# A change to a kernel

A Trainium2 kernel in raw Bass for eight cores. Each change is traced through the code before it is run; then its result is given, and at the end why.

## The inputs

The reference program's inputs, by name, type and shape, before any split over the cores:

~~~text
x: float32 [8, 64, 256]
ctx_768: float32 [8, 1601, 192]
L0_xattn_Wq: float32 [256, 1024]
L0_xattn_Wk: float32 [192, 1024]
L0_xattn_Wv: float32 [192, 1024]
L0_xattn_Wo: float32 [1024, 256]
L0_xattn_bo: float32 [256]
L0_attn_norm_w: float32 [256]
L0_attn_x_proj_w: float32 [144, 256]
L0_attn_dt_proj_w: float32 [256, 16]
L0_attn_dt_proj_b: float32 [256]
L0_attn_A_log: float32 [256, 64]
L0_attn_D: float32 [256]
L0_attn_out_proj_w: float32 [256, 256]
L0_ffn_weight: float32 [256, 256]
L0_ffn_bias: float32 [256]
~~~

## The kernel

This version passes the check below. Parts that the changes do not touch are left out, as marked.

~~~python
from contextlib import ExitStack
import numpy as np
import concourse.bass as bass
import concourse.mybir as mybir
F32 = mybir.dt.float32
F32R = mybir.dt.float32r
I32 = mybir.dt.int32
ALU = mybir.AluOpType
ACT = mybir.ActivationFunctionType
AX = mybir.AxisListType
P = 128
NCORES = 8
NQ, DM = 64, 256
NK, DC = 1601, 192
HEADS, DH = 16, 64
INNER = HEADS * DH
PAIRS = INNER // P
# ... lines 18 to 22 left out
KT = -(-NK // P)
KLAST = NK - (KT - 1) * P
NKP = NK + NK % 2
NG = 4
GROUPS = [(-(-KT * g // NG), -(-KT * (g + 1) // NG) - -(-KT * g // NG)) for g in range(NG)]
CHUNKS = [(k * P, min(n * P, NK - k * P)) for k, n in GROUPS]
RH, RW = DC + 2, 2 * DC + 2
PARTS = [(0, 32), (32, 32)]
NP = len(PARTS)
LAST = NP - 1
TILES = HEADS * NQ // P
TILE_PART = [p for p, (_, n) in enumerate(PARTS) for _ in range(HEADS * n // P)]
FIRST_TILE = [HEADS * q0 // P for q0, _ in PARTS]
LAST_TILE = [HEADS * (q0 + n) // P - 1 for q0, n in PARTS]
HEADS_IN = [P // n for _, n in PARTS]
RUNS = []
for part, (_, tokens_in) in enumerate(PARTS):
    if RUNS and RUNS[-1][2] == tokens_in:
        RUNS[-1] = (RUNS[-1][0], RUNS[-1][1] + 1, tokens_in)
    else:
        RUNS.append((part, 1, tokens_in))
# ... lines 44 to 48 left out
QGROUPS = HEADS // 4
EARLY_Q = -(-HEADS_IN[0] // 4)
Q_BATCHES = [(0, EARLY_Q), (EARLY_Q, EARLY_Q + 1), (EARLY_Q + 1, QGROUPS)]
WARM_UP = 11
PT_BUFS = 4
def tile_groups_needed(t):
    p = TILE_PART[t]
    return -(-HEADS_IN[p] * (t - FIRST_TILE[p] + 1) // 4)
SLOTS = TILES + 3
# ... lines 58 to 69 stand in the diff
              "dta": [4, 4, 5, 6, 7, 8, 0, 0], "dtx": [4],
              "u": [4, 4, 5, 7, 7, 8, 9, 9],
              "decay": [4, 5, 6, 7, 8, 9, 0, 0],
              "scan": [5, 6, 7, 8, 9, 10, 11, 12],
              "gate": [6, 7, 10, 11, 12, 13, 12, 13],
# ... lines 75 to 81 stand in the diff
REDUCE_ON_DVE = [[i for i in order if p == LAST and i in (6, 7)] for p, order in enumerate(REDUCE_ORDER)]
# ... lines 83 to 89 stand in the diff
def misc_turns():
# ... lines 91 to 102 stand in the diff
        for p, name, _ in at_step(step):
            if name == "project" and p < LAST:
                turns.append((name, p))
    return turns
MISC_TURNS = misc_turns()
def dta_on_act(p, i):
    return p == LAST and i in (6, 7)
def dta_on_dve(p, i):
    return p == LAST and i == 0
# ... lines 112 to 120 stand in the diff
def key_rows(kt):
    return P if kt < KT - 1 else KLAST
def build_program():
    nc = bass.Bass("TRN2", target_bir_lowering=False)
    def din(name, shape):
        return nc.dram_tensor(name, shape, F32, kind="ExternalInput").ap()
    x_d = din("x", [NQ, DM])
    ctx_d, ctxT_d = din("ctx", [NK, DC]), din("ctxT", [P + 2 * DT, NK])
    wq_d, wk_d = din("wq", [QGROUPS, P, 2, 256]), din("wk", [QGROUPS, P, 2, 256])
    wv_d, wo_d = din("wv", [DC, INNER]), din("wo", [P, PAIRS, DM])
    bo_d, fb_d = din("bo", [DM]), din("ffn_b", [DM])
    cols_d, negA_d = din("cols", [P, 6]), din("a_log", [P, 2, STATE])
    xp_dt_d, xpT_d = din("xp_dt", [RANK, DM]), din("xpT", [P, 2, 2 * STATE])
    dtwT_d, opT_d, fw_d = din("dtwT", [RANK, DM]), din("opT", [P, 2, DM]), din("ffn_w", [P, 2, DM])
    out_d = nc.dram_tensor("out", [NQ, DM], F32, kind="ExternalOutput").ap()
    bc_scratch = nc.dram_tensor("bc_scratch", [P * NQ], F32, kind="Internal").ap()
    es = ExitStack()
    def sb(name, shape, dt=F32):
        return es.enter_context(nc.sbuf_tensor(name, shape, dt))
    def sem(name):
        return es.enter_context(nc.semaphore(name))
# ... lines 142 to 145 left out
    wo, wo_sum, wo_mean = sb("wo_s", [P, PAIRS, DM]), sb("wo_sum", [P, PAIRS]), sb("wo_mean", [P, PAIRS])
    opT, opc, op_mean = sb("opT_s", [P, 2, DM]), sb("op_centered", [P, 2, DM]), sb("op_mean", [P, 2])
    xpT, WdtT, wdT = (sb(n, s) for n, s in (("xpT_s", [P, 2, 2 * STATE]), ("WdtT", [P, 2, DM]), ("wdT", [P, 2, DM])))
    negA, cols = sb("negA", [P, 2, STATE]), sb("cols_s", [P, 6])
    norm_c, dtb_c, D_c = cols[:, 0:2], cols[:, 2:4], cols[:, 4:6]
    bias_r, bo_r = sb("bias_r", [NQ, DM]), sb("bo_r", [NQ, DM])
    fw = sb("fw", [P, 2 * DM])
    fw_scale, fw_inv = sb("fw_scale", [P, 2 * DM // FP6_BLOCK]), sb("fw_inv", [P, 2 * DM // FP6_BLOCK])
    x0, xT0 = sb("x0", [NQ, DM]), sb("xT0", [P, 2, NQ])
    xb, xbT = sb("xb", [NQ, DM]), sb("xbT", [P, 2, NQ])
# ... lines 156 to 159 left out
    rows = sb("rows", [P, KT, RW], F32R)
    cmax, nmax = sb("cmax", [P, 2, NG]), sb("nmax", [P, 2])
    prob = sb("prob", [P, NK])
    ptH = [sb(f"ptH{i}", [P, 4, P], F32R) for i in range(PT_BUFS)]
    ptL = [sb(f"ptL{i}", [P, 4, P], F32R) for i in range(PT_BUFS)]
    oraw = sb("oraw", [P, RW])
    rinv, olow, osb = sb("rinv", [P, 1]), sb("olow", [P, DC]), sb("osb", [P, DC])
    oT = sb("oT", [P, 2, P])
    ao = sb("ao", [P, PAIRS, NQ])
# ... lines 169 to 179 left out
    dtx = [sb("dtx" + i, [P, 2, n]) for i, n in per_part]
    wsq = [sb("wsq" + i, [P, n]) for i, n in per_part]
    dsum = sb("dsum", [P, 2, PARTS[LAST][1]])
# ... lines 183 to 186 left out
    decay_buf = [sb(f"decay{k}", [P, swords[k]]) for k in range(2)]
# ... lines 188 to 194 left out
    bcr = [(ct[:].bitcast(F32) if p == LAST else bcr_buf)[:, 0:2 * STATE * n].rearrange("p (w s q) -> p w s q", w=2, s=STATE)
           for p, (_, n) in enumerate(PARTS)]
    HW = DM // 2
# ... lines 198 to 210 left out
    qd = bcr_buf[:, KT * DC:KT * DC + INNER].rearrange("p (m c) -> p m c", m=PAIRS)
    xp_dt, dtwT = (bcr_buf[0:RANK, KT * DC + INNER + DM * k:KT * DC + INNER + DM * k + DM] for k in range(2))
    fw_tmp = [decay_buf[1][:, 2048 + 2 * DM * i:2048 + 2 * DM * (i + 1)] for i in range(4)]
    bank = [es.enter_context(nc.psum_tensor(f"bank{i}", [P, 512], F32)) for i in range(8)]
    o_bank, misc = bank[6], bank[7]
    Q_BANK, QP_BANK = [bank[4], bank[5], bank[4]], [bank[6 + j % 2] for j in range(QGROUPS)]
    bc_ps = [(bank[0] if p == LAST else misc)[:, 0:n] for p, (_, n) in enumerate(PARTS)]
    z_ps = [(bank[1] if p == LAST else misc)[:, n:3 * n].rearrange("p (h q) -> p h q", h=2) for p, (_, n) in enumerate(PARTS)]
    ms_ps = [(bank[7] if p == LAST else misc)[:, 3 * n:4 * n] for p, (_, n) in enumerate(PARTS)]
    red_ps = [[bank[h + 2 * (p < LAST)][:, 0:256] for h in range(2)] for p in range(NP)]
    c_ps, out_ps, var_ps, fT_ps = bank[4], bank[5], bank[6], bank[2]
# ... lines 222 to 224 left out
    s_ct = [sem(f"ctx_columns_loaded{c}") for c in range(NG)]
    s_raw = [sem(f"ctx_rows_loaded{g}") for g in range(NG)]
# ... lines 227 to 237 left out
    s_wmean, s_woc, s_opc = sem("weight_means"), sem("wo_centered_ready"), sem("out_proj_centered_ready")
    s_xbc, s_xbt = sem("residual_centered"), sem("residual_transposed")
    s_scores, s_nmax, s_exp = sem("scores_summed"), sem("negmax"), sem("exp_done")
# ... lines 241 to 260 left out
    def wait(eng, s, value):
        if value > 0:
            eng.wait_ge(s, value)
# ... lines 264 to 268 left out
        def sync():
            eng.wait_ge(s, count[0])
# ... lines 271 to 274 left out
    def chunk(p, i):
        h, g = i % 2, i // 2
        return h, g, slice(g * NS[p], (g + 1) * NS[p])
    def tokens(p):
        return slice(PARTS[p][0], PARTS[p][0] + PARTS[p][1])
    def dta_done(p, i):
        if dta_on_dve(p, i):
            return s_dtaD, chunks_done(dta_on_dve, p, i, True)
        return s_dtaP, chunks_done(dta_on_pool, p, i, True)
    def u_done(p, i):
        on = u_on_dve(p, i)
        return (s_uD if on else s_uP), chunks_done(u_on_dve, p, i, on)
    def gate_done(p, i):
        on = gate_on_dve(p, i)
        return (s_gD if on else s_gP), chunks_done(gate_on_dve, p, i, on)
    def pt_of(t, g):
# ... lines 291 to 296 stand in the diff
    ACT_STATES = [act_states[2 * i:2 * i + 2] if i < 5 else act_states[10:] for i in range(6)]
    def decay_done(p, i):
        if dta_on_act(p, i):
            return s_dAx, act_states.index(NS[p] * i + NS[p] - 1) + 1
        return s_dA, sum(not dta_on_act(pp, ii) for pp in range(p + 1) for ii in range(NCH[pp] if pp < p else i + 1))
    def misc_turn(name, k):
        return MISC_TURNS.index((name, k))
    def qprime_columns(q, j, run):
        p0, count, n = run
# ... lines 306 to 314 left out
    def spread(v, p):
        return v.unsqueeze(1).broadcast_to([P, 2, PARTS[p][1]])
    QUANT_OPS = 13
    def quantize_op(eng, k, src, v, b, c2, d, scale, inv, out, factor=None):
        n = scale.shape[1]
        blocks = [P, n, FP6_BLOCK]
        c1 = out
        if k == 0:
            return eng.tensor_reduce(scale, by_block(src), AX.X, ALU.max, apply_absolute_value=True)
        if k == 1:
            return eng.tensor_scalar(scale, scale, 1.0 / FP6_MAX / 8, SCALE_FLOOR / 8, ALU.mult, ALU.max)
        if k == 2:
            return eng.reciprocal(inv, scale)
        if k == 3:
            return eng.tensor_tensor(by_block(v), by_block(src), inv.unsqueeze(2).broadcast_to(blocks), ALU.mult)
        if k == 4:
            return eng.tensor_tensor(b.bitcast(I32), v.bitcast(I32), exp_bits[:].broadcast_to([P, n * FP6_BLOCK]),
# ... lines 332 to 340 left out
        if k == 9:
            return eng.tensor_tensor(d, d, c1, ALU.subtract)
        if k == 10:
            return eng.tensor_tensor(b, b, c2, ALU.subtract)
        if k == 11:
            return eng.tensor_tensor(d, d, b, ALU.min)
        if factor is None:
            return eng.tensor_tensor(by_block(out), by_block(d), scale.unsqueeze(2).broadcast_to(blocks), ALU.mult)
        return eng.scalar_tensor_tensor(by_block(out), by_block(d), factor, scale.unsqueeze(2).broadcast_to(blocks),
                                        ALU.mult, ALU.mult)
    with es, nc.Block() as block:
        @block.sync
        def _(sp_):
# ... lines 354 to 361 left out
            def load_rows(g):
                k0, n = GROUPS[g]
                full = n if k0 + n < KT else n - 1
                src = ctx_d[k0 * P:(k0 + full) * P, :].rearrange("(k p) d -> p k d", k=full)
                sp_.dma_start(raw[:, k0:k0 + full, :], src).then_inc(s_raw[g], 16)
# ... lines 367 to 370 left out
            for c in range(NG):
# ... lines 372 to 374 left out
            for g in range(NG):
                load_rows(g)
            sp_.dma_start(wo[:], wo_d).then_inc(s_wo, 16)
# ... lines 378 to 386 left out
            for p, (q0, n) in enumerate(PARTS):
                sp_.wait_ge(s_bc, p + 1)
                mine = bc_scratch[P * q0:P * (q0 + n)]
                sp_.dma_start(mine.rearrange("(s q) -> s q", q=n), bc[p][:]).then_inc(s_bcst, 16)
                sp_.wait_ge(s_rowL, NG)
                sp_.wait_ge(s_qp, QGROUPS)
                sp_.wait_ge(s_wdt_mm, 1)
                if p == LAST:
                    sp_.wait_ge(s_scores, NG * TILES)
# ... lines 396 to 399 left out
                for w in range(2):
                    for k in range(BC_LOADS):
                        states = slice(STATE // BC_LOADS * k, STATE // BC_LOADS * (k + 1))
                        src = mine.rearrange("(w s q) -> w s q", w=2, q=n)[w, states]
# ... lines 404 to 408 left out
        def _(pool):
# ... lines 410 to 416 left out
            pool.memset(mean_mat[:], 1.0 / DM)
            pool.memset(exp_bits[:], 0x7F800000)
            pool.memset(rows[:, :, DC:DC + 1].bitcast(F32), 1.0)
            pool.memset(rows[:, :, DC + 1:RH].bitcast(F32), 0.0)
# ... lines 421 to 423 left out
            for c, (c0, n) in enumerate(CHUNKS):
                pool.wait_ge(s_ctTh, c + 1)
                low = ctT[DT:P, c0:c0 + n]
                pool.tensor_tensor(low, ctB[DT:P, c0:c0 + n], low.bitcast(F32), ALU.subtract).then_inc(s_ctT, 1)
            pool.wait_ge(s_ctT, NG)
            for g, (k0, n) in enumerate(GROUPS):
                pool.wait_ge(s_rowH, g + 1)
                full = n if k0 + n < KT else n - 1
                last = pool.tensor_tensor(rows[:, k0:k0 + full, RH:RW], raw[:, k0:k0 + full, :],
                                          rows[:, k0:k0 + full, 0:DC].bitcast(F32), ALU.subtract)
                if full < n:
                    link(last)
                    last = pool.tensor_tensor(rows[0:KLAST, KT - 1, RH:RW], raw[0:KLAST, KT - 1, :],
                                              rows[0:KLAST, KT - 1, 0:DC].bitcast(F32), ALU.subtract)
                last.then_inc(s_rowL, 1)
            pool.wait_ge(s_rowL, NG)
            pool.wait_ge(s_ident, 1)
# ... lines 441 to 449 stand in the diff
                rs0, rs1 = rs[p][:, 0, :], rs[p][:, 1, :]
                if name == "project":
# ... lines 452 to 457 stand in the diff
                    pool.memset(dA[p][:, :, :, 0], 0.0).then_inc(s_decay0, 1)
                    if p == 0:
                        pool.memset(hs[p][:, :, :, 0], 0.0).then_inc(s_carried, 1)
                if name == "project" and p < LAST:
                    pool.wait_ge(s_sq, p + 1)
                    pool.tensor_tensor(xw[p][:], rc[:, :, tokens(p)], norm_c[:].unsqueeze(2).broadcast_to([P, 2, n]), ALU.mult)
                    mark(pool.tensor_tensor(xD[p][:], rc[:, :, tokens(p)], D_c[:].unsqueeze(2).broadcast_to([P, 2, n]), ALU.mult))
                if name == "rs" and p < LAST:
# ... lines 466 to 471 left out
                if name == "dt_bias" and p < LAST:
                    pool.wait_ge(s_misc, misc_turn("project", p) + 1)
                    link(pool.tensor_tensor(zdt[p][:], zdt[p][:], spread(rs1, p), ALU.mult))
                    pool.tensor_tensor(zdt[p][:], zdt[p][:], dtb_c[:].unsqueeze(2).broadcast_to([P, 2, n]), ALU.add).then_inc(s_z[p], 1)
# ... lines 476 to 480 left out
                if name == "dt" and p < LAST:
# ... lines 482 to 486 left out
                if name == "dtx" and p < LAST:
                    sync()
                    pool.tensor_tensor(dtx[p][:], xw[p][:], dt_[p][:], ALU.mult).then_inc(s_dtx[p], 1)
                if name in ("dta", "u", "gate"):
                    h, g, s = chunk(p, i)
                if name == "dta" and dta_on_pool(p, i):
                    pool.tensor_tensor(dA[p][:, h, s, 1:], dt_[p][:, h, :].unsqueeze(1).broadcast_to([P, NS[p], n]),
                                       negA[:, h, s].unsqueeze(2).broadcast_to([P, NS[p], n]), ALU.mult).then_inc(s_dtaP, 1)
                if name == "u" and not u_on_dve(p, i):
                    pool.wait_ge(s_dtx[p], 1)
                    pool.wait_ge(s_bcr[p][0][g * BC_LOADS // SG[p]], 16)
                    pool.tensor_tensor(hs[p][:, h, s, 1:], dtx[p][:, h, :].unsqueeze(1).broadcast_to([P, NS[p], n]),
                                       bcr[p][:, 0, s, :], ALU.mult).then_inc(s_uP, 1)
                if name == "gate" and not gate_on_dve(p, i):
# ... lines 501 to 508 left out
        def _(act):
# ... lines 510 to 513 left out
            act.activation(x0guess[:], x0log[:], ACT.Exp, scale=-0.5).then_inc(s_guess, 1)
            act.wait_ge(s_x0T, 1)
            act.activation(xT0[:].rearrange("p h q -> p (h q)"), bank[5][:, 0:2 * NQ], ACT.Copy).then_inc(s_xT0, 1)
            def place_q(batch):
# ... lines 518 to 520 left out
                act.activation(qd[0:DH, 2 * j0:2 * j1, 0:NQ],
                               b[0:DH, 0:P * (j1 - j0)].rearrange("p (m q) -> p m q", q=NQ),
                               ACT.Copy, scale=DH ** -0.5).then_inc(s_qdA, j1 - j0)
            def qprime_high(j):
                act.wait_ge(s_qp, j + 1)
                for run in RUNS:
                    act.activation(qprime_columns(qpH, j, run), qprime_bank(j, run), ACT.Copy).then_inc(s_qpH, 1)
            def columns_tail(c):
                c0, n = CHUNKS[c]
                act.wait_ge(s_ct[c], 32)
                act.activation(ctT[:, c0:c0 + n], ctB[:, c0:c0 + n], ACT.Copy).then_inc(s_ctTh, 1)
            def rows_high(g):
                k0, n = GROUPS[g]
                full = n if k0 + n < KT else n - 1
                act.wait_ge(s_raw[g], 16 * (1 + (full < n)))
                last = act.activation(rows[:, k0:k0 + full, 0:DC], raw[:, k0:k0 + full, :], ACT.Copy)
                if full < n:
                    last = act.activation(rows[0:KLAST, KT - 1, 0:DC], raw[0:KLAST, KT - 1, :], ACT.Copy)
                last.then_inc(s_rowH, 1)
            def exp_of_chunk(t, c):
                c0, n = CHUNKS[c]
                act.wait_ge(s_nmax, t + 1)
                wait(act, s_pt, NG * (t - 1) + c + 1)
                act.activation(prob[:, c0:c0 + n], bank[c][:, 0:n], ACT.Exp,
                               bias=nmax[:, t % 2:t % 2 + 1]).then_inc(s_exp, 1)
            def high_of_group(t, g):
                k0, n = GROUPS[g]
                i = NG * t + g
                act.wait_ge(s_pt, i + 1)
                wait(act, s_pv, i + 1 - PT_BUFS)
                act.activation(ptH[i % PT_BUFS][:, 0:n, :], pt_of(t, g)[:, 0:n * P].rearrange("p (n q) -> p n q", n=n),
                               ACT.Copy).then_inc(s_ptH, 1)
            def copy_o(t):
                act.wait_ge(s_pv, NG * (t + 1))
                wait(act, s_o, t)
                act.activation(oraw[:], o_bank[:, 0:RW], ACT.Copy).then_inc(s_oraw, 1)
            def copy_oT(t):
                act.wait_ge(s_oT, t + 1)
                act.activation(oT[:, 0, :], oT_of(t)[:, 0:P], ACT.Copy)
                act.activation(oT[0:DT, 1, :], oT_of(t)[0:DT, P:2 * P], ACT.Copy).then_inc(
                    s_misc if t < TILES - 1 else s_last_oT, 1)
            def copy_ao(t):
                p = TILE_PART[t]
                m0 = (t - FIRST_TILE[p]) * HEADS_IN[p] // 2
                act.wait_ge(s_ao, t + 1)
                act.activation(ao[:, m0:m0 + HEADS_IN[p] // 2, tokens(p)],
                               ao_of(t)[:, 0:DH].rearrange("p (m q) -> p m q", q=PARTS[p][1]), ACT.Copy).then_inc(
                                   s_misc if t < TILES - 1 else s_last_ao, 1)
            def act_decays(batch):
                act.wait_ge(s_dt[LAST], 1)
                act.wait_ge(s_negA, 1)
                for k in ACT_STATES[batch]:
                    h, g, s = chunk(LAST, k // NS[LAST])
                    s0 = s.start + k % NS[LAST]
                    act.activation(dA[LAST][:, h, s0, 1:], dt_[LAST][:, h, :], ACT.Exp,
                                   scale=negA[:, h, s0:s0 + 1]).then_inc(s_dAx, 1)
            def tail(p, name, i):
                n = PARTS[p][1]
                if name == "rsqrt":
                    act.wait_ge(s_var, p + 1)
                    link(act.activation(rlog[:, :, 0:n], ve[:, :, 0:n], ACT.Ln))
                    act.activation(rguess[:, :, 0:n], rlog[:, :, 0:n], ACT.Exp, scale=-0.5).then_inc(s_rsq, 1)
                if name == "softplus":
                    act.wait_ge(s_z[p], 1)
                    if p < LAST:
                        link(act.activation(sp[p][:], zdt[p][:], ACT.Abs))
                        act.activation(dt_[p][:], zdt[p][:], ACT.Relu)
                        link(act.activation(sp[p][:], sp[p][:], ACT.Exp, scale=-1.0))
# ... lines 589 to 591 left out
                if name == "decay" and p > 0 and i == 0:
                    act.wait_ge(s_scan, CH0[p])
                    act.activation(hs[p][:, :, :, 0], hs[p - 1][:, :, :, PARTS[p - 1][1]], ACT.Copy).then_inc(s_carried, 1)
                if name == "decay" and p == LAST and i < len(ACT_STATES) - 1:
                    act_decays(i)
                if name == "decay" and not dta_on_act(p, i):
# ... lines 598 to 600 left out
                if name == "decay" and p == LAST and i == len(ACT_STATES) - 1:
                    act_decays(i)
                if name == "ffn_quant":
# ... lines 604 to 607 left out
                    act.activation(fguess[:], flog[:], ACT.Exp, scale=-0.5).then_inc(s_frsq, 1)
                if name == "ffn_transpose":
                    act.wait_ge(s_fT, 1)
                    act.activation(fqT[:].rearrange("p h q -> p (h q)"), fT_ps[:, 0:P], ACT.Copy).then_inc(s_fqT, 1)
            place_q(0)
            for c in range(NG):
                columns_tail(c)
            for j in range(EARLY_Q):
                qprime_high(j)
            place_q(1)
            for t in range(SLOTS):
                for c in range(NG):
# ... lines 620 to 627 stand in the diff
                        exp_of_chunk(t - 1, 3)
                    if 0 <= t - 2 < TILES - 1 and c == 1:
                        copy_o(t - 2)
                    if t == TILES and c == 2:
                        high_of_group(t - 1, 2)
# ... lines 633 to 638 stand in the diff
                        tail(p, name, i)
                    if t < TILES and c == 3:
                        exp_of_chunk(t, 0)
                    if t == 0 and c == 0:
                        qprime_high(EARLY_Q)
                    if t == 0 and 1 <= c <= 2:
                        rows_high(c - 1)
                    if t == 0 and c == NG - 1:
                        place_q(2)
# ... lines 648 to 651 left out
                    if step == WDT_STEP:
# ... lines 653 to 655 left out
                        act.wait_ge(s_wdt_mm, 1)
                        for k in range(2):
                            act.activation(xpT[:, k, :], xpT[:, k, :], ACT.Copy, scale=norm_c[:, k:k + 1])
                            last = act.activation(WdtT[:, k, :], misc[:, DM * k:DM * k + DM], ACT.Copy,
                                                  scale=norm_c[:, k:k + 1])
                        last.then_inc(s_misc, 1)
                    if step in WO_STEPS:
                        share = WO_STEPS.index(step)
                        each = PAIRS // len(WO_STEPS)
# ... lines 665 to 673 stand in the diff
                            act.activation(opc[:, k, :], opT[:, k, :], ACT.Copy, scale=1.0 / DM,
                                           accum_out=op_mean[:, k:k + 1]).then_inc(s_wmean, 1)
                    if step == XB_STEP:
                        act.wait_ge(s_xbt, 1)
                        act.activation(xbT[:].rearrange("p h q -> p (h q)"), misc[:, 0:2 * NQ], ACT.Copy).then_inc(s_misc, 1)
                    if step == FW_STEP:
                        act.wait_ge(s_fwT, 1)
                        act.activation(wdT[:].rearrange("p h d -> p (h d)"), misc[:], ACT.Copy).then_inc(s_misc, 1)
            for step in range(4 * SLOTS, LAST_STEP + 1):
# ... lines 683 to 685 left out
        def _(dve):
# ... lines 687 to 697 left out
            dve.tensor_scalar(x0[:], x0[:], mv[:, 0:1], x0rs[:], ALU.subtract, ALU.mult).then_inc(s_x0, 1)
# ... lines 699 to 705 left out
            def qprime_low(j):
                dve.wait_ge(s_qpH, (j + 1) * len(RUNS))
                for run in RUNS:
                    dve.tensor_tensor(qprime_columns(qpL, j, run), qprime_bank(j, run),
                                      qprime_columns(qpH, j, run).bitcast(F32), ALU.subtract).then_inc(s_qpL, 1)
            def columns(c):
# ... lines 712 to 715 left out
                dve.tensor_tensor(ctL[:, c0:c0 + n], ctA[:, c0:c0 + n], ctH[:, c0:c0 + n].bitcast(F32),
                                  ALU.subtract).then_inc(s_ctL, 1)
            def chunk_max(t, c):
                _, n = CHUNKS[c]
                dve.wait_ge(s_scores, NG * t + c + 1)
                ins = dve.tensor_reduce(cmax[:, t % 2, c:c + 1], bank[c][:, 0:n], AX.X, ALU.max)
                if c == NG - 1:
                    link(ins)
                    wait(dve, s_exp, NG * (t - 1))
                    dve.tensor_reduce(nmax[:, t % 2:t % 2 + 1], cmax[:, t % 2, :], AX.X, ALU.max,
                                      negate=True).then_inc(s_nmax, 1)
            def low_of_group(t, g):
                k0, n = GROUPS[g]
                i = NG * t + g
                dve.wait_ge(s_ptH, i + 1)
# ... lines 731 to 737 stand in the diff
                    else:
                        dve.wait_ge(s_pv, NG * (t + 1))
                    dve.reciprocal(rinv[:], o[:, DC:DC + 1]).then_inc(s_norm, 1)
                if k == 1:
                    dve.wait_ge(s_norm, 2 * t + 1)
                    dve.tensor_scalar(olow[:], o[:, RH:RW], rinv[:], None, ALU.mult).then_inc(s_norm, 1)
                if k == 2:
                    dve.wait_ge(s_norm, 2 * t + 2)
                    wait(dve, s_oT, t)
                    dve.scalar_tensor_tensor(osb[:], o[:, 0:DC], rinv[:], olow[:], ALU.mult, ALU.add).then_inc(s_o, 1)
            def add_out(t):
                p = TILE_PART[t]
                n, x = PARTS[p][1], rc[:, :, tokens(p)]
                if t == 0:
                    dve.wait_ge(s_misc, misc_turn("xb", 0) + 1)
                dve.wait_ge(s_op, t + 1)
                before = xbT[:, :, tokens(p)] if t == FIRST_TILE[p] else x
                dve.tensor_tensor(x, misc[:, 0:2 * n].rearrange("p (h q) -> p h q", h=2), before, ALU.add).then_inc(s_misc, 1)
                if t == LAST_TILE[p]:
                    dve.wait_ge(s_misc, misc_turn("out", t) + 1)
                    dve.tensor_tensor(sq[:, :, 0:n], x, x, ALU.mult).then_inc(s_sq, 1)
# ... lines 759 to 766 left out
            def tail(p, name, i):
# ... lines 768 to 771 left out
                if name == "project":
                    if p < LAST:
# ... lines 774 to 780 left out
                    if p < LAST:
                        dve.tensor_copy(zdt[p][:], z_ps[p]).then_inc(s_misc, 1)
                if name == "project" and p == LAST:
                    mark(dve.tensor_tensor(xw[p][:], x, norm_c[:].unsqueeze(2).broadcast_to([P, 2, n]), ALU.mult))
                    mark(dve.tensor_tensor(xD[p][:], x, D_c[:].unsqueeze(2).broadcast_to([P, 2, n]), ALU.mult))
                if name == "rs" and p == LAST:
# ... lines 787 to 789 left out
                if name == "dt_bias" and p == LAST:
# ... lines 791 to 794 left out
                    mark(dve.tensor_tensor(zdt[p][:], zdt[p][:], dtb_c[:].unsqueeze(2).broadcast_to([P, 2, n]), ALU.add))
# ... lines 796 to 799 left out
                if name == "dt" and p == LAST:
                    dve.wait_ge(s_sp, p + 1)
                    dve.scalar_tensor_tensor(dt_[p][:], zdt[p][:], 0.0, sp[p][:], ALU.max, ALU.add).then_inc(s_dt[p], 1)
                if name == "dtx" and p == LAST:
                    dve.wait_ge(s_dt[p], 1)
                    sync()
                    dve.tensor_tensor(dtx[p][:], xw[p][:], dt_[p][:], ALU.mult).then_inc(s_dtx[p], 1)
                if name in ("dta", "u", "scan", "gate"):
                    h, g, s = chunk(p, i)
                if name == "dta" and dta_on_dve(p, i):
# ... lines 810 to 813 left out
                    dve.tensor_tensor(dA[p][:, h, s, 1:], dt_[p][:, h, :].unsqueeze(1).broadcast_to([P, NS[p], n]),
                                      negA[:, h, s].unsqueeze(2).broadcast_to([P, NS[p], n]), ALU.mult).then_inc(s_dtaD, 1)
                if name == "u" and u_on_dve(p, i):
# ... lines 817 to 820 left out
                    dve.tensor_tensor(hs[p][:, h, s, 1:], dtx[p][:, h, :].unsqueeze(1).broadcast_to([P, NS[p], n]),
                                      bcr[p][:, 0, s, :], ALU.mult).then_inc(s_uD, 1)
                if name == "scan":
# ... lines 824 to 831 left out
                if name == "gate" and gate_on_dve(p, i):
# ... lines 833 to 836 left out
                if name == "bank":
                    dve.wait_ge(s_red, 2 * p + i + 1)
                    mark(dve.tensor_reduce(ysum[p][:, i, :], red_ps[p][i].rearrange("p (k q) -> p q k", q=n), AX.X, ALU.add))
                if name == "reduce" and i in REDUCE_ON_DVE[p]:
# ... lines 841 to 843 left out
                if name == "y":
                    sync()
                    if p == LAST:
# ... lines 847 to 878 left out
                if name == "ffn_out":
                    dve.wait_ge(s_fo, 1)
                    dve.scalar_tensor_tensor(out_sb[:], out_ps[0:NQ, 0:DM], out_mean[:], bias_r[:], ALU.add, ALU.add).then_inc(s_sum, 1)
            place_q(0)
            for c in range(NG // 2):
# ... lines 884 to 887 left out
            for c in range(NG // 2, NG):
                columns(c)
            for t in range(SLOTS):
                for c in range(NG):
                    step = 4 * t + c
                    if t < TILES:
                        if 0 <= t - 2 and c == 1:
                            normalize_o(t - 2, 0)
                        chunk_max(t, c)
                        if 0 <= t - 2 and c == 1:
                            normalize_o(t - 2, 1)
                        if 1 <= t:
# ... lines 900 to 921 stand in the diff
                        place_q(2)
                    if step in LATE_QK:
                        qprime_low(LATE_QK[step])
                    if step == XB_STEP - 2:
                        dve.wait_ge(s_xb, 16)
                        dve.wait_ge(s_vec, 16 * 3)
                        link(dve.tensor_tensor(xb[:], xb[:], bo_r[:], ALU.add))
                        link(dve.bn_stats(xst[:], xb[:]))
                        link(dve.bn_aggr(xmv[:], xst[:]))
                        dve.wait_ge(s_xT0, 1)
                        dve.tensor_scalar(xbc[:], xb[:], xmv[:, 0:1], None, ALU.subtract).then_inc(s_xbc, 1)
# ... lines 933 to 943 left out
        def _(pe):
# ... lines 945 to 948 left out
            for k in range(2):
                last = pe.transpose(bank[5][:, NQ * k:NQ * k + NQ], x0[:, P * k:P * k + P], ident[0:NQ, 0:NQ])
# ... lines 951 to 962 left out
            def project_qk(j):
                pe.wait_ge(s_wk[j], 16)
                need = min(j1 for _, j1 in Q_BATCHES if j < j1)
                wait(pe, s_qpL, (j - 1) * len(RUNS))
# ... lines 967 to 977 left out
            def scores(t, c):
# ... lines 979 to 986 left out
                wait(pe, s_exp, NG * (t - 1) + c + 1)
                o = bank[c][:, 0:n]
                keys = slice(c0, c0 + n)
# ... lines 990 to 1001 left out
            def transpose_group(t, g):
                k0, n = GROUPS[g]
                pe.wait_ge(s_exp, NG * t + g + 1)
                if t < TILES - 1 or g < 2:
                    wait(pe, s_ptL, NG * t + g - 1)
                for k in range(n):
                    m = key_rows(k0 + k)
                    last = pe.transpose(pt_of(t, g)[0:m, k * P:k * P + P], prob[:, (k0 + k) * P:(k0 + k) * P + m], ident[:])
                last.then_inc(s_pt, 1)
            def pv_group(t, g):
                k0, n = GROUPS[g]
                i = NG * t + g
                pe.wait_ge(s_ptL, i + 1)
                if t == 0:
# ... lines 1016 to 1028 stand in the diff
                pe.wait_ge(s_o, t + 1)
                if t < TILES - 1:
                    wait(pe, s_misc, misc_turn("o", t))
                pe.transpose(oT_of(t)[:, 0:P], osb[:, 0:P], ident[:])
                pe.transpose(oT_of(t)[0:DT, P:2 * P], osb[:, P:DC], ident[:]).then_inc(s_oT, 1)
            def project_v(t):
                p = TILE_PART[t]
                n = PARTS[p][1]
                if t == 0:
                    pe.wait_ge(s_wv, 32)
                if t < TILES - 1:
                    pe.wait_ge(s_misc, misc_turn("ao", t))
                else:
                    pe.wait_ge(s_last_oT, 1)
                heads = range(HEADS_IN[p])
                def head(k):
                    c = ((t - FIRST_TILE[p]) * HEADS_IN[p] + k) * DH
                    o = ao_of(t)[DH * (k % 2):DH * (k % 2) + DH, n * (k // 2):n * (k // 2) + n]
                    return slice(c, c + DH), o, slice(n * k, n * k + n)
                for k in heads:
                    c, o, q = head(k)
                    pe.matmul(o, wv_a[:, c], oT[:, 0, q], start=k < 2, stop=False)
                for k in heads:
                    c, o, q = head(k)
                    last = pe.matmul(o, wv_b[:, c], oT[0:DT, 1, q], start=False, stop=k >= HEADS_IN[p] - 2)
                last.then_inc(s_ao, 1)
            def project_out(t):
# ... lines 1056 to 1063 stand in the diff
                for h in range(2):
                    for m in range(m0, m0 + HEADS_IN[p] // 2):
                        last = pe.matmul(misc[:, n * h:n * h + n], wo[:, m, P * h:P * h + P], ao[:, m, tokens(p)],
                                         start=m == m0, stop=m == m0 + HEADS_IN[p] // 2 - 1)
                last.then_inc(s_op, 1)
            def tail(p, name, i):
                n = PARTS[p][1]
                tok = tokens(p)
                if name == "project":
                    turn = ("project", p) if p < LAST else ("out", LAST_TILE[p])
                    pe.wait_ge(s_misc, misc_turn(*turn) + (p == LAST))
# ... lines 1075 to 1086 left out
                if name == "rows":
# ... lines 1088 to 1090 left out
                    for m in range(PAIRS):
                        last = pe.matmul(var_ps[0:NQ, 1:2], ao[:, m, :], wo_mean[:, m:m + 1], start=m == 0, stop=m == PAIRS - 1)
                    last.then_inc(s_mean, 1)
                if name == "reduce" and i in REDUCE_ON_PE[p]:
                    h, g, s = chunk(p, i)
                    per = 256 // n
                    half = [k for k in REDUCE_ON_PE[p] if k % 2 == h]
                    pe.wait_ge(*gate_done(p, i))
                    for s0 in range(s.start, s.stop, per):
                        last = pe.matmul(red_ps[p][h], ident[:], dA[p][:, h, s0:s0 + per, 1:], start=i == half[0] and s0 == s.start,
                                         stop=i == half[-1] and s0 + per == s.stop)
                    if i == half[-1]:
                        last.then_inc(s_red, 1)
                    if i == half[0]:
                        pe.wait_ge(s_xD[p], 1)
                        pe.matmul(red_ps[p][h][:, 0:n], ident[:], xD[p][:, h, :], start=False, stop=False)
                if name == "y_proj":
# ... lines 1108 to 1114 left out
                    for h in range(2):
                        pe.matmul(out_ps[0:NQ, 0:DM], yT[:, h, :], opT[:, h, :], start=False, stop=False)
# ... lines 1117 to 1123 left out
                if name == "ffn_out":
                    pe.wait_ge(s_fqT, 1)
                    for h in range(2):
                        last = pe.matmul(out_ps[0:NQ, 0:DM], fqT[:, h, :], wdT[:, h, :], start=False, stop=h == 1)
                    last.then_inc(s_fo, 1)
            project_q(0)
            for j in range(EARLY_Q):
                project_qk(j)
            project_q(1)
            for t in range(SLOTS):
                for c in range(NG):
# ... lines 1135 to 1140 stand in the diff
                    if 1 <= t < TILES:
                        transpose_group(t - 1, c)
                    if t == TILES and c == 0:
                        transpose_group(t - 1, 0)
                    if 0 <= t - 2 < TILES - 1 and c == 0:
                        pv_group(t - 2, 3)
# ... lines 1147 to 1159 stand in the diff
                    if t == TILES and c == 2:
# ... lines 1161 to 1170 stand in the diff
                        project_q(2)
                    if step in LATE_QK:
                        project_qk(LATE_QK[step])
                    if step == WDT_STEP:
                        pe.wait_ge(s_small, 16 * 5)
                        pe.wait_ge(s_qpL, QGROUPS * len(RUNS))
                        wait(pe, s_misc, misc_turn("wdt", 0))
                        for k in range(2):
                            last = pe.matmul(misc[:, DM * k:DM * k + DM], xp_dt[:, P * k:P * k + P], dtwT,
                                             start=True, stop=True)
                        last.then_inc(s_wdt_mm, 1)
                    if step == XB_STEP:
                        pe.wait_ge(s_xbc, 1)
                        wait(pe, s_misc, misc_turn("xb", 0))
# ... lines 1185 to 1187 left out
                    if step == FW_STEP:
                        pe.wait_ge(s_fwq, QUANT_OPS)
                        wait(pe, s_misc, misc_turn("fw", 0))
                        for k in range(4):
                            h, o = k // 2, k % 2
                            last = pe.transpose(misc[:, P * k:P * k + P], fw[:, DM * o + P * h:DM * o + P * h + P], ident[:])
# ... lines 1194 to 1200 left out
def kernel(x, ctx_768, L0_xattn_Wq, L0_xattn_Wk, L0_xattn_Wv, L0_xattn_Wo, L0_xattn_bo, L0_attn_norm_w,
# ... lines 1202 to 1211 left out
    shared = {
# ... lines 1213 to 1215 left out
        "wo": whole(np.asarray(L0_xattn_Wo).reshape(PAIRS, P, DM).transpose(1, 0, 2)),
# ... lines 1217 to 1225 left out
    for b in range(NCORES):
        ctx = np.asarray(ctx_768[b])
        ctxT = ctx.T
        in_maps.append({"x": whole(np.asarray(x[b])), "ctx": whole(ctx),
# ... lines 1230 to 1232 left out
~~~

## The check

Each version is built for the chip and then run in the instruction-level simulator with its race detector on. The run must end, and the outputs must be finite and agree with the reference within bounds. A version can fail by a data race, a semaphore race, a deadlock, NaN or inf, wrong values, a read of memory that it has not written, or a refusal by the build. The simulator fills memory that was never written with NaN and refuses most reads of bytes that still belong to an earlier tile.

## Change 1, to the kernel above

~~~diff
--- before.py
+++ after.py
@@ -58,12 +58,12 @@
 def stages_of(p):
     if p < LAST:
         at = {"project": [0], "rsqrt": [0], "rs": [1], "dt_bias": [1], "softplus": [2], "dt": [2],
-              "dta": [3, 4, 5, 6, 7, 8, 9, 10], "dtx": [3],
-              "u": [3, 4, 4, 6, 7, 8, 9, 10],
-              "decay": [4, 4, 6, 6, 9, 9, 9, 9],
-              "scan": [4, 6, 8, 8, 8, 9, 13, 13],
-              "gate": [6, 11, 11, 11, 12, 13, 14, 15],
-              "reduce": [13, 17, 17, 17, 17, 17, 17, 17],
+              "dta": [3, 3, 3, 3, 4, 5, 6, 7], "dtx": [3],
+              "u": [4, 6, 3, 4, 5, 6, 7, 8],
+              "decay": [4, 4, 6, 6, 6, 11, 11, 11],
+              "scan": [6, 7, 7, 9, 15, 15, 16, 16],
+              "gate": [11, 11, 11, 11, 12, 13, 14, 15],
+              "reduce": [17, 17, 17, 17, 17, 17, 17, 17],
               "bank": [23, 23], "y": [24]}
     else:
         at = {"project": [0], "rsqrt": [0], "rs": [1], "dt_bias": [2], "softplus": [2], "dt": [3], "rows": [3],
@@ -75,7 +75,7 @@
               "reduce": [7, 8, 11, 12, 13, 14, 13, 14],
               "bank": [14, 14], "y": [14], "y_proj": [19], "ffn_quant": [20], "ffn_transpose": [21], "ffn_out": [22]}
     return [(f"{name} {i}", step) for name, steps in at.items() for i, step in enumerate(steps)]
-TIMETABLE = sorted((4 * (LAST_TILE[p] + 3) + 1 + at, -p, k, *name.split())
+TIMETABLE = sorted((4 * (LAST_TILE[p] + 3) + at, -p, k, *name.split())
                    for p in range(NP) for k, (name, at) in enumerate(stages_of(p)))
 LAST_STEP = TIMETABLE[-1][0]
 REDUCE_ORDER = [[int(i) for _, pp, _, name, i in TIMETABLE if name == "reduce" and -pp == p] for p in range(NP)]
@@ -83,7 +83,7 @@
 REDUCE_ON_PE = [[i for i in order if i not in on_dve] for order, on_dve in zip(REDUCE_ORDER, REDUCE_ON_DVE)]
 WDT_STEP, XB_STEP, FW_STEP = 13, 9, 29
 LATE_QK = {4 + k: EARLY_Q + 1 + k for k in range(QGROUPS - EARLY_Q - 1)}
-WO_STEPS, OP_STEP = (6, 10), 14
+WO_STEPS, OP_STEP = (6, 9), 14
 FWQ_STEPS = [step for step in range(7, 4 * TILES) if step % 4 != 2]
 def at_step(step):
     return [(-p, name, int(i)) for when, p, _, name, i in TIMETABLE if when == step]
@@ -91,12 +91,16 @@
     turns = []
     for step in range(LAST_STEP + 1):
         t, c = step // 4, step % 4
-        if 0 <= t - 3 < TILES and c == 0:
-            turns.append(("out", t - 3))
-        if 0 <= t - 2 < TILES - 1 and c == 2:
+        if 0 <= t - 2 < TILES - 1 and c == (2 if t < TILES else 3):
             turns.append(("o", t - 2))
         if 0 <= t - 2 < TILES - 1 and c == 3:
             turns.append(("ao", t - 2))
+        if 0 <= t - 2 < TILES - 2 and c == 3:
+            turns.append(("out", t - 2))
+        if t == TILES + 1 and c == 2:
+            turns.append(("out", t - 3))
+        if t == TILES + 1 and c == 3:
+            turns.append(("out", t - 2))
         for name, when in (("wdt", WDT_STEP), ("xb", XB_STEP), ("fw", FW_STEP)):
             if step == when:
                 turns.append((name, 0))
@@ -112,9 +116,9 @@
 def dta_on_pool(p, i):
     return not dta_on_act(p, i) and not dta_on_dve(p, i)
 def u_on_dve(p, i):
-    return i < 6 if p == LAST else i < 3
+    return i < 6 if p == LAST else i < 2
 def gate_on_dve(p, i):
-    return i in ((0, 1, 6, 7) if p == LAST else (0,))
+    return p == LAST and i in (0, 1, 6, 7)
 def chunks_done(where, p, i, yes):
     n = sum(where(pp, ii) == yes for pp in range(p) for ii in range(NCH[pp]))
     return n + sum(where(p, ii) == yes for ii in range(i + 1))
@@ -291,6 +295,8 @@
         return bank[4 + g % 2] if t < TILES - 1 or g < 2 else bank[g - 2]
     def oT_of(t):
         return misc if t < TILES - 1 else bank[4]
+    def o_of(t):
+        return o_bank if t < TILES - 1 else bank[2]
     def ao_of(t):
         return misc if t < TILES - 1 else bank[5]
     act_states = [NS[LAST] * i + k for i in range(NCH[LAST]) if dta_on_act(LAST, i) for k in range(NS[LAST])]
@@ -441,9 +447,13 @@
             for k in range(2):
                 link(pool.tensor_tensor(fold[:, NQ * k:NQ * k + NQ], ident[:, 0:NQ], ident[:, NQ:P], ALU.add))
             pool.tensor_tensor(fold[:], fold[:], mean_mat[:], ALU.mult).then_inc(s_const, 1)
-            pool.wait_ge(s_wmean, 1)
-            pool.tensor_tensor(wo[:], wo[:], wo_mean[:].unsqueeze(2).broadcast_to([P, PAIRS, DM]), ALU.subtract).then_inc(s_woc, 1)
-            pool.wait_ge(s_wmean, 3)
+            half = PAIRS // len(WO_STEPS)
+            for k in range(len(WO_STEPS)):
+                pool.wait_ge(s_wmean, k + 1)
+                mine = slice(half * k, half * k + half)
+                pool.tensor_tensor(wo[:, mine], wo[:, mine], wo_mean[:, mine].unsqueeze(2).broadcast_to([P, half, DM]),
+                                   ALU.subtract).then_inc(s_woc, 1)
+            pool.wait_ge(s_wmean, len(WO_STEPS) + 2)
             pool.tensor_tensor(opc[:], opT[:], op_mean[:].unsqueeze(2).broadcast_to([P, 2, DM]), ALU.subtract).then_inc(s_opc, 1)
             def tail(p, name, i):
                 n = PARTS[p][1]
@@ -452,6 +462,7 @@
                     if p == 0:
                         pool.wait_ge(s_qpL, QGROUPS * len(RUNS))
                         pool.wait_ge(s_ctL, NG)
+                    if p == 1:
                         pool.wait_ge(s_fwq, QUANT_OPS)
                     if p >= 2:
                         pool.wait_ge(s_y, p - 1)
@@ -620,8 +631,6 @@
                     step = 4 * t + c
                     if 1 <= t <= TILES and c == 0:
                         exp_of_chunk(t - 1, 1)
-                    if 0 <= t - 3 and c == 0:
-                        copy_ao(t - 3)
                     if 1 <= t <= TILES and c == 0:
                         exp_of_chunk(t - 1, 2)
                     if 1 <= t <= TILES and c == 1:
@@ -633,6 +642,7 @@
                         high_of_group(t - 1, 3)
                     if 0 <= t - 2 < TILES and c == 3:
                         copy_oT(t - 2)
+                        copy_ao(t - 2)
                     if 1 <= t <= TILES and (t < TILES or c < 2):
                         high_of_group(t - 1, c)
                     for p, name, i in at_step(step):
@@ -665,9 +675,9 @@
                         act.wait_ge(s_wo, 16)
                         for k in range(each * share, each * (share + 1)):
                             mark(act.activation(wo[:, k, :], wo[:, k, :], ACT.Copy, accum_out=wo_sum[:, k:k + 1]))
-                        if step == WO_STEPS[-1]:
-                            sync()
-                            act.activation(wo_mean[:], wo_sum[:], ACT.Copy, scale=1.0 / DM).then_inc(s_wmean, 1)
+                        sync()
+                        mine = slice(each * share, each * (share + 1))
+                        act.activation(wo_mean[:, mine], wo_sum[:, mine], ACT.Copy, scale=1.0 / DM).then_inc(s_wmean, 1)
                     if step == OP_STEP:
                         act.wait_ge(s_small, 16 * 5)
                         for k in range(2):
@@ -731,7 +741,7 @@
                 dve.tensor_tensor(ptL[i % PT_BUFS][:, 0:n, :], pt_of(t, g)[:, 0:n * P].rearrange("p (n q) -> p n q", n=n),
                                   ptH[i % PT_BUFS][:, 0:n, :].bitcast(F32), ALU.subtract).then_inc(s_ptL, 1)
             def normalize_o(t, k):
-                o = oraw if t < TILES - 1 else o_bank
+                o = oraw if t < TILES - 1 else o_of(t)
                 if k == 0:
                     if t < TILES - 1:
                         dve.wait_ge(s_oraw, t + 1)
@@ -900,22 +910,22 @@
                             low_of_group(t - 1, c)
                         if 0 <= t - 2 and c == 1:
                             normalize_o(t - 2, 2)
-                        if 0 <= t - 3 and c == 0:
-                            add_out(t - 3)
+                        if 0 <= t - 2 and c == 3:
+                            add_out(t - 2)
                     if t == TILES and c == 0:
                         low_of_group(t - 1, 0)
                         normalize_o(t - 2, 0)
                         normalize_o(t - 2, 1)
                         low_of_group(t - 1, 1)
                         normalize_o(t - 2, 2)
-                        add_out(t - 3)
                     if t == TILES and c == 1:
                         low_of_group(t - 1, 2)
                         low_of_group(t - 1, 3)
-                    if t == TILES + 1 and c == 0:
+                    if t == TILES + 1 and c == 2:
                         for k in range(3):
                             normalize_o(t - 2, k)
-                    if TILES < t and c == 0:
+                        add_out(t - 3)
+                    if t == TILES + 2 and c == 0:
                         add_out(t - 3)
                     if t == 0 and c == NG - 1:
                         qprime_low(EARLY_Q)
@@ -1016,13 +1026,15 @@
                     pe.wait_ge(s_rowL, g + 1)
                 if t == 0 and g == 0:
                     pe.wait_ge(s_qpL, QGROUPS * len(RUNS))
-                if g == 0:
+                if g == 0 and t < TILES - 1:
                     wait(pe, s_oraw, t)
+                if g == 0 and t == TILES - 1:
+                    pe.wait_ge(s_exp, NG * t + 3)
                 for k in range(n):
                     m = key_rows(k0 + k)
-                    pe.matmul(o_bank[:, 0:RW], ptH[i % PT_BUFS][0:m, k, :], rows[0:m, k0 + k, :],
+                    pe.matmul(o_of(t)[:, 0:RW], ptH[i % PT_BUFS][0:m, k, :], rows[0:m, k0 + k, :],
                               start=k0 + k == 0, stop=False)
-                    last = pe.matmul(o_bank[:, 0:RH], ptL[i % PT_BUFS][0:m, k, :], rows[0:m, k0 + k, 0:RH],
+                    last = pe.matmul(o_of(t)[:, 0:RH], ptL[i % PT_BUFS][0:m, k, :], rows[0:m, k0 + k, 0:RH],
                                      start=False, stop=k0 + k == KT - 1)
                 last.then_inc(s_pv, 1)
             def transpose_o(t):
@@ -1056,8 +1068,7 @@
                 p = TILE_PART[t]
                 n = PARTS[p][1]
                 m0 = (t - FIRST_TILE[p]) * HEADS_IN[p] // 2
-                if t == 0:
-                    pe.wait_ge(s_woc, 1)
+                wait(pe, s_woc, (m0 + HEADS_IN[p] // 2 - 1) // (PAIRS // len(WO_STEPS)) + 1 if p == 0 else 0)
                 pe.wait_ge(s_misc, misc_turn("out", t))
                 if t == TILES - 1:
                     pe.wait_ge(s_last_ao, 1)
@@ -1135,6 +1146,8 @@
                     step = 4 * t + c
                     if t < TILES:
                         scores(t, c)
+                    if 0 <= t - 2 < TILES - 2 and c == 3:
+                        project_v(t - 2)
                     if t == 1 and c == 0:
                         pe.wait_ge(s_qdA, QGROUPS)
                         pe.wait_ge(s_qdD, QGROUPS)
@@ -1147,13 +1160,16 @@
                     if t == TILES and c == 0:
                         for g in range(1, NG):
                             transpose_group(t - 1, g)
-                    if 0 <= t - 3 and c == 0:
-                        project_out(t - 3)
                     if 1 <= t < TILES and c == 2:
                         pv_group(t - 1, 0)
                     if 1 <= t < TILES and c == 3:
                         pv_group(t - 1, 1)
+                    if 0 <= t - 2 < TILES - 2 and c == 3:
+                        project_out(t - 2)
+                    if 1 <= t < TILES and c == 3:
                         pv_group(t - 1, 2)
+                    if 0 <= t - 2 < TILES - 2 and c == 2:
+                        transpose_o(t - 2)
                     if t == TILES and c == 1:
                         pv_group(t - 1, 0)
                         pv_group(t - 1, 1)
@@ -1161,10 +1177,14 @@
                         pv_group(t - 1, 2)
                     if t == TILES and c == 3:
                         pv_group(t - 1, 3)
-                    if 0 <= t - 2 < TILES and c == 2:
                         transpose_o(t - 2)
-                    if 0 <= t - 2 < TILES and c == 3:
                         project_v(t - 2)
+                    if t == TILES + 1 and c == 2:
+                        transpose_o(t - 2)
+                        project_out(t - 3)
+                    if t == TILES + 1 and c == 3:
+                        project_v(t - 2)
+                        project_out(t - 2)
                     if t == 0 and c == 1:
                         project_qk(EARLY_Q)
                     if t == 0 and c == NG - 1:
~~~

### Trace

1. Hunks in order.
- stages_of(0): new steps for dta, u, decay, scan, gate, reduce.
- TIMETABLE: base loses its +1.
- WO_STEPS becomes (6, 9).
- misc_turns: order of s_misc turns.
- u_on_dve and gate_on_dve: part 0 keeps u 0, 1 and no gate on DVE (s_uD, s_uP, s_gD, s_gP).
- o_of: tile 7 output in bank[2].
- Pool: wo centred in two halves (s_wmean, s_woc); s_fwq wait moves to p == 1.
- ACT: copy_ao moves to c == 3; wo_mean written by halves.
- DVE: normalize_o uses o_of; add_out moves.
- PE: pv_group waits s_exp for tile 7; project_out waits s_woc by half; project_v, project_out, transpose_o move.

2. Constants. TILES = 8, LAST_TILE = [3, 7], HEADS_IN = [4, 4], PAIRS = 8, EARLY_Q = 1, SLOTS = 11. Part 0 starts at step 24, part 1 at step 40.

3. Turn list by hand: xb 0 (step 9), o0 1 (10), ao0 2 and out0 3 (11), wdt 4 (13), o1 to out1 5-7, o2 to out2 8-10, o3 11 (22), ao3 12 and out3 13 (23), project0 14 (24), o4 to out4 15-17, fw 18 (29), o5 to out5 19-21, o6 22 and ao6 23 (35), out6 24 (38), out7 25 (39). Each has one increment: copy_oT, copy_ao, add_out, the ACT copies, or DVE's `zdt` copy. DVE's add_out runs tiles 0-5 at c == 3 of slots 2-7, tile 6 at step 38, tile 7 at step 40. That is eight, in list order.

4. Is there a cycle in an ordinary slot, say t = 3? PE at c == 2 ends with transpose_o(1), which waits s_o >= 2 (DVE at c == 1) and s_misc >= 5 (wdt copied at ACT step 13). At c == 3 PE runs scores, then project_v(1) with s_misc >= 6, given by copy_oT(1). ACT reaches that first at c == 3. ACT copy_ao(1) then waits s_ao, which PE has just issued. PE transpose_group(2, 3) needs s_ptL >= 10, given at DVE c == 1. pv_group(2, 1) needs the same value, and project_out(1) needs s_misc >= 7. DVE low_of_group(2, 3) needs high_of_group(2, 3), which comes after copy_ao, and add_out(1) follows. No PE wait before project_out(1) needs DVE past c == 2. The slot advances.

5. Slot 2, first trip: add_out(0) waits s_misc >= 1 for xbT, then s_op. project_out(0) waits s_woc >= (0+1)//4+1 = 1. Tiles 1, 2, 3 give 1, 2, 2; part 1 gives 0, but PE has already passed 2. The pairs read are 0-1, 2-3, 4-5, 6-7, so each value covers its half.

6. wo halves. ACT step 6 writes wo[:, 0:4], syncs, then writes wo_mean[:, 0:4]; step 9 does 4:8. Pool centres 0:4 after s_wmean >= 1 while ACT may be in 4:8, and these bytes are disjoint. The op means raise s_wmean to 4 and Pool waits `len(WO_STEPS) + 2` = 4. All increments are ACT's, a strict FIFO, so no wait is met by a different one. The `rows` matmuls read all of wo_mean, and PE has passed s_woc >= 2, which follows both mean writes.

7. The end of the tiles. PE step 32: transpose(7,0), pv_group(6,3), transposes 1-3. The last needs s_exp >= 32, from ACT step 33, which needs nothing later of PE. ACT high_of_group(7,2) and (7,3) come at step 34 with s_pv >= 27 and 28, and pv_group(6,3) has given 28. DVE's low groups then finish, PE's pv groups follow, and step 35 runs pv_group(7,3), transpose_o(6) with s_misc >= 22 (out5 at step 31), and project_v(6) with 23.

8. Step 38: DVE normalises tile 7 (s_pv >= 32, s_oT >= 7), then add_out(6) waits s_op >= 7. PE transpose_o(7) waits s_o >= 8, given before add_out, then project_out(6) with s_misc >= 24. Step 39: project_v(7) waits s_last_oT; project_out(7) waits s_misc >= 25 and s_last_ao. No cycle here either. oT is rewritten only after copy_ao(6) waited s_ao >= 7.

9. bank[2] for tile 7. Does the start matmul overrun live scores? `pe.wait_ge(s_exp, NG * t + 3)` = 31 means the exp of chunk 2 is done, and that exp waited s_nmax behind the chunk maxima. pt_of(7, ·) uses banks 4, 5, 0, 1. red_ps[0][0] is also bank[2], but part 0 reduces at step 24+17 = 41, after PE waited s_o >= 8 at step 38, the end of DVE's reads. The old reduce step of 13 would have been 37; it is gone. PE transposes of tile 7 in banks 0 and 1 are drained through s_ptL before part 1's project.

10. Step 40 holds both add_out(7) and part 1's project. PE's project waits s_misc >= 25+1. If DVE ran its tail first it would hang. DVE's printed body places add_out before place_q(2), LATE_QK and XB blocks, with no tail call among them; the tail must lie in the omitted lines after them. Order holds.

11. Part 0 on Pool: dta 0-3 and dtx and u2 at step 27 (dta, dtx, u in list order, so s_dtx is given first), then u3-7 at 28-32. Gates 0-7 fall at 35-39. Scans are 30, 31, 31, 33, 39, 39, 40, 40, later than gates 4-7 by step. Gate 4 waits for DVE. Does DVE before scan 7 wait for Pool after gate 4? Part 1's DVE project sorts ahead of scans 6 and 7 and prints only xw and xD from x; PE's project waits s_misc. Pool's part 1 work is memsets. Lines 774 to 780 are left out, and nothing printed makes DVE need them there. ACT decays at 28, 30, 35 follow dta at 27-31.

12. Counts: u on DVE 0, 1 and on Pool 2-7 ascend; gates on Pool ascend 1-8; `gate_done` and `u_done` derive from the predicates, so part 1's s_gD starts at 0 consistently. Scans ascend, and s_scan reaches 8 before part 1's carry. PE's reduces at 41 wait for gate 7; the DVE and Pool work behind it needs no later PE step.

13. s_fwq wait: fw_tmp lies in decay_buf[1]. Part 0 writes dA[0]; the map from part to buffer is left out, but the two-buffer pool and the `p >= 2` wait on s_y p - 1 indicate alternation, so dA[0] is decay_buf[0]. Pool's memset of dA[1] is now the first Pool write to that buffer and has the wait. ACT's writes follow s_dt[LAST] from DVE at step 43, past the quantiser steps. PE still waits s_fwq before reading fw.

14. Weighing: no certain fault found. The riskiest new access is tile 7's accumulation in bank[2], closed by the s_exp wait before it and by `pe.wait_ge(s_o, t + 1)` before the reduce. What remains is unseen DVE waits around part 1's project and the hidden aliases of decay_buf. The forecast is a pass.

Verdict before the run: it passes the check (chance of passing: 82 in 100).

### Result

The version passed the check. It also gave the right result on a Trainium2 chip.

## Why change 1 passed

A near version failed with a data race:

~~~text
PsumBankConflict: PSUM bank conflict (core 0): PE WRITE(bank2) and the earlier DVE READ(bank2) both use PSUM bank 2, partitions 0-31, and nothing orders them: the earlier instruction is DVE instruction #153 and engine PE is only synchronized with DVE instructions through #149.
[cut]
~~~

From that version to this one:

~~~diff
--- before.py
+++ after.py
@@ -64,5 +64,5 @@
               "scan": [6, 7, 7, 9, 15, 15, 16, 16],
               "gate": [11, 11, 11, 11, 12, 13, 14, 15],
-              "reduce": [13, 17, 17, 17, 17, 17, 17, 17],
+              "reduce": [17, 17, 17, 17, 17, 17, 17, 17],
               "bank": [23, 23], "y": [24]}
     else:
~~~

The easiest place to break is `bank[2]`, which now has one more user. `o_of(t)` puts tile 7's attention output there, and `red_ps` for part 0, h = 0, is `bank[h + 2]`, the same bank.

Part 0 starts at step 4 * (3 + 3) = 24. In the near version, the first entry of `reduce` is 13, so PE starts that reduction at step 37. DVE reads tile 7's output in `normalize_o` only at step 38. The PE wait covering those reads, `pe.wait_ge(s_o, t + 1)` in `transpose_o(7)`, needs 8 and also stands at step 38, after the reduction in PE's program.

The message reports exactly such a pair: a PE write and a DVE read of bank 2, with PE synchronised only through DVE #149 and the read at #153. The read is likely one of `normalize_o`'s reads of `o`; the message does not name it.

With 17, every part 0 reduction stands at step 41. PE has then passed `s_o` >= 8, incremented by DVE's last read of tile 7's output in that bank.

The rule comes from the PSUM page and the message: two engines' accesses to one bank and quadrant need an order, reads included. At the other end, `pe.wait_ge(s_exp, NG * t + 3)`, 31, protects chunk 2's scores from tile 7's first matmul.

The trace in hindsight. The forecast was right. Step 9 decided it: it found that `red_ps` shares bank[2], and gave both the `s_exp` wait and the `s_o` wait. Its 37 is the near version's step under the new base.

Step 11 is false in "Pool's part 1 work is memsets": Pool also has dta 1-5, u 6 and 7, and gates 2-5 of part 1. Those come after the project stage, so the conclusion stands.

Step 10 placed DVE's tail call in left-out lines, step 11 left lines 774 to 780 open, and step 13 guessed the map from parts to `decay_buf`. The passing run settles these doubts for the simulator's check, and the chip run gave the right result. The recounted turns, 0 to 25, and the `s_woc` values 1, 1, 2, 2 agree with the code.

To carry over. When a change moves a result into another PSUM bank, list every other user of that bank and work out its step under the new timetable. Then check that a wait on the last read stands before the next writer in that writer's own program.
